# A change to a kernel

A Trainium2 kernel in raw Bass. Each change is traced through the code before it is run; then its result is given, and at the end why.

## The inputs

From the reference program:

~~~python
kernel_name = 'mk_gnn_preln_d1_gnn_r8_93fdd7'
_drawn_inputs = setup_inputs
def setup_inputs(seed: int=0):
    np.random.seed(seed)
    _w = jnp.asarray
    def _rec_inputs():
        import jax
        import jax.numpy as jnp
        _gk = jax.random.key(seed)
        x = -0.000202 + 1 * jax.random.normal(jax.random.fold_in(_gk, 1), (6250, 128), jnp.float32)
        _s = jax.random.randint(jax.random.fold_in(_gk, 2), (100000,), 0, 6250, jnp.int32)
        _d = jax.random.randint(jax.random.fold_in(_gk, 3), (100000,), 0, 6250, jnp.int32)
        _loop = jnp.arange(6250, dtype=jnp.int32)
        src = jnp.concatenate([_s, _d, _loop])
        dst = jnp.concatenate([_d, _s, _loop])
        _o = jnp.argsort(dst, stable=True)
        src = src[_o]
        dst = dst[_o]
        edge_type_3 = jax.random.randint(jax.random.fold_in(_gk, 12), (206250,), 0, 3, jnp.int32)
        node_type_3 = jax.random.randint(jax.random.fold_in(_gk, 13), (6250,), 0, 3, jnp.int32)
        return (x, src, dst, edge_type_3, node_type_3)
    x, src, dst, edge_type_3, node_type_3 = _rec_inputs()
    def _L0_gnn_setup():
        import jax, jax.numpy as jnp
        import numpy as np
        N_NODES = 6250
        N_EDGES = 100000
        D = 128
        T = 3
        NODE_IN = D + T * D
        key = jax.random.key(seed)
        ks = jax.random.split(key, 8)
        scale = 0.05
        return {'node_feature': jax.random.normal(ks[0], (N_NODES, D), jnp.float32), 'W_e': jax.random.normal(ks[1], (T, D, D), jnp.float32) * scale, 'b_e': jnp.zeros((T, D), jnp.float32), 'W_n': jax.random.normal(ks[2], (T, D, NODE_IN), jnp.float32) * scale, 'b_n': jnp.zeros((T, D), jnp.float32), 'edge_src': jax.random.randint(ks[3], (N_EDGES,), 0, N_NODES, jnp.int32), 'edge_dst': jax.random.randint(ks[4], (N_EDGES,), 0, N_NODES, jnp.int32), 'edge_type': jax.random.randint(ks[5], (N_EDGES,), 0, T, jnp.int32), 'node_type': jax.random.randint(ks[6], (N_NODES,), 0, T, jnp.int32)}
    _L0_gnn_all = _L0_gnn_setup()
    _L0_gnn_in = {k: v for k, v in _L0_gnn_all.items() if k in ('W_e', 'b_e', 'W_n', 'b_n')}
    del _L0_gnn_all
    return {'x': x, 'src': src, 'dst': dst, 'edge_type_3': edge_type_3, 'node_type_3': node_type_3, 'L0_gnn_W_e': _L0_gnn_in['W_e'], 'L0_gnn_b_e': _L0_gnn_in['b_e'], 'L0_gnn_W_n': _L0_gnn_in['W_n'], 'L0_gnn_b_n': _L0_gnn_in['b_n']}
def setup_inputs(seed=0):
    import zlib
    import numpy as np
    out = dict(_drawn_inputs(seed))
    spreads = {'L0_gnn_b_e': (0.0, 0.1), 'L0_gnn_b_n': (0.0, 0.1)}
    factors = {}
    for name, (base, spread) in spreads.items():
        noise = np.random.default_rng([zlib.crc32(name.encode()), seed]).standard_normal(out[name].shape)
        drawn = base * np.exp(spread * noise) if base else spread * noise
        out[name] = jnp.asarray(drawn.astype(out[name].dtype))
    for name, factor in factors.items():
        out[name] = (out[name] * factor).astype(out[name].dtype)
    return out
~~~

## The kernel

This version passes the check below. Parts that the changes do not touch are left out, as marked.

~~~python
import concourse.bass as bass
from concourse import mybir
from contextlib import ExitStack
F32 = mybir.dt.float32
I32 = mybir.dt.int32
BF16 = mybir.dt.bfloat16
F16 = mybir.dt.float16
ALU = mybir.AluOpType
ACT = mybir.ActivationFunctionType
AX_X = mybir.AxisListType.X
P = 128
T = 3
EPS = 1e-5
TPG = 4
GE = TPG * P
UN = 4
HN = 8
MN = 8
CHUNKS = (8, 24)
XB = 4
DEVIATE = (6, 18)
FAR = 1 << 20
PAD_SRC = 2666666
PAD_TYPE = -T * PAD_SRC
BATCHES = 22
BW = 2
WT = 15
WE = WT * P
LEAD = 4
SLOTS = 6
OFF = (0, 3, 9, 11)
WID = (8, 8, 7, 9)
WS = 9
MID = 9
WG = 20
D_OFF = (0, 4, 8, 12, 16, 20, 24, 29, 32, 35, 39, 43, 47, 51, 55)
D_WID = (9, 9, 8, 8, 8, 7, 7, 6, 7, 8, 8, 8, 8, 8, 9)
D_WS = 9
D_MID = 29
D_AT = 7
SL = 64
CUT = (0, 10, 20, 29, 39, 47, 55, 64)
UNITS = ((0, 1), (2, 3), (4, 5, 6))
OWN = ((0, 1, 2, 3), (5, 6, 7, 8), (10, 11, 12, 13, 14))
CROSS = (4, 9)
BG = BW * len(UNITS)
HALF = 64
LEFT = 32
HB = 49
HOTS = 3
WIDE = 8
WAKE = 10
MC = 7
SLOPE = 15.5
SLACK = 64
AHEAD = 72
def build(nc, x, src, dst, etype, ntype, w_e, b_e, w_n, b_n, out):
    N, D = x.shape
    E = src.shape[0]
    NB = -(-N // P)
    NF = N // P
    NR = N - NF * P
    NR16 = NR // 16 * 16
    G = -(-E // GE)
    GF = E // GE
    ER = E - GF * GE
    TD = T * D
    NW = BATCHES * BW
    E0 = E - NW * WE
    LR = LEAD + NW
    GD = -(-E0 // GE)
    NS = GD
    SF = E0 // GE
    SR = E0 - SF * GE
    PIECES = len(CUT) - 1
    NQ = T * BATCHES
    NA = LEFT + NB * P + SL
    NP = D // P + T
    SB_ = 2
    GB = SB_ + 1
    ES = SB_ * GE
    WC = (WT + 1) // 2
    EW = ES + WC * P
    JT = HB * D_WS
    COUNT = (P, GD - P)
    assert D == P and NR and ER and GF == G - 1 and NB == MC * 7 and NB == HB
    assert SF == GD - 1 and SR and LR <= HALF and LR % 16 == 0 and BW * SL <= 128 and max(D_WID) == D_WS and WT % 2 == 1
    assert HB * max(z - a for a, z in zip(CUT, CUT[1:])) <= 512 and CUT[-1] == SL
    assert 5 * EW <= T * NA and EW % 4 == 0 and OFF[-1] + WS == WG and D_OFF[-1] + D_WS == SL and T * JT < 2048
    assert LEFT >= D_MID and SLOPE * G * 1.0 <= N and P < GD <= 2 * P
    table = nc.dram_tensor("message_table", [NB * P, TD], F32, kind="Internal").ap()
    table_rows = table.rearrange("n (t d) -> (n t) d", t=T)
    kept_planes = nc.dram_tensor("kept_planes", [(T - 1) * MC, P, MC * 3 * D], BF16, kind="Internal").ap()
    own_hT = nc.dram_tensor("own_hT", [NB, D, P], F32, kind="Internal").ap()
    D0, D1 = 1, NS - 7
    def group_at(s):
        return NS - 1 - s
    DENSE = [("build", k) for k in range(BG)]
# ... lines 99 to 103 left out
    EARLY = BG
    SIZE = {"prod": 3, "finish": 9}
    BUILD_SIZE = (2, 2, 3)
    def size(piece):
        kind, i = piece
        return BUILD_SIZE[i % 3] if kind == "build" else SIZE[kind]
# ... lines 110 to 113 left out
        hand, at, room = {}, EARLY, 0.0
# ... lines 115 to 122 left out
    def touches(g, i):
        return SLOPE * g - SLACK - MID <= (i + 1) * P - 1 and SLOPE * g + AHEAD + WG > i * P
    def wide_touches(w, i):
        first = SLOPE / TPG * (E0 // P + w * WT)
        return first - SLACK - D_MID <= (i + 1) * P - 1 and first + AHEAD + SL > i * P
    def plan(hand):
        at = {i: s for s in range(D0, D1 + 1) for kind, i in hand[s] if kind == "prod"}
# ... lines 130 to 140 left out
    HAND = dealt([])
    for _ in range(6):
        HAND = dealt([f + 1 for f in plan(HAND)[4]])
    PROD_STEP, LAST, READY, ORDER, FIN = plan(HAND)
    def pieces(s):
        return HAND.get(s, [])
    LATE = [j for j in range(NB) if FIN[j] > LAST[NQ - 2] + 2]
    SECOND = LATE[1::2]
    def bank_last(j):
        return max([k for k in range(j) if (k in SECOND) == (j in SECOND)], default=None)
    STEPS = FIN[-1] + 3
    ADD_S, ADD_D, THROUGH = [], [], []
# ... lines 153 to 162 left out
    def sums_of(s):
        return [q for q in range(NQ) if LAST[q] + 1 == s]
    def turns_of(s):
        return [q for q in range(NQ) if LAST[q] + 1 == s]
    def adds_of(s):
        return [q for q in range(NQ) if LAST[q] + 2 == s]
    def fin_at(s):
        return [j for j in range(NB) if FIN[j] == s]
    SPLIT = (-1, -1, -1, 0, 0, 0, 2)
    def splits_at(s):
        return [m for m in range(MC) if SPLIT[m] == s]
    def kept_step(k):
        t, c = divmod(k, MC)
        a, z = (PROD_STEP[t * BATCHES * MC] if t else SPLIT[-1]) + 5, PROD_STEP[((t + 1) * BATCHES - 2) * MC]
        return a + (z - 6 - a) * c // (MC - 1)
    KEEP = [kept_step(k) for k in range((T - 1) * MC)]
    FETCH = [PROD_STEP[((k // MC + 1) * BATCHES - 1) * MC + k % MC] for k in range((T - 1) * MC)]
    def keeps_at(s):
        return [k for k in range((T - 1) * MC) if KEEP[k] == s]
    def fetches_at(s):
        return [k for k in range((T - 1) * MC) if FETCH[k] == s]
    with ExitStack() as ctx:
        def sb(name, shape, dt=F32):
            return ctx.enter_context(nc.sbuf_tensor(name, shape, dt))
        def sem(name):
            return ctx.enter_context(nc.semaphore(name))
# ... lines 189 to 194 left out
        def prep(a, k):
            return a[:, k * EW:(k + 1) * EW]
        def near(a):
            return a[:, 0:ES].rearrange("p (b j) -> p b j", b=SB_)
        def far(a):
            return a[:, ES:EW]
        e_src, e_dst, e_typ = (prep(flat, k).bitcast(I32) for k in range(3))
        e_rel, e_ok = (prep(flat, k) for k in (3, 4))
        e_idx = rows[:, 0:SB_, :, :].rearrange("p s u d -> p s (u d)")
        e_key = prep(mem, 0)
        FW = EW - ES
# ... lines 206 to 208 left out
        AB = HB * BW * SL
        KEPT = [u for own in OWN for u in own]
        JW = HB * sum(D_WID[u] for u in KEPT)
        JAT = {u: HB * sum(D_WID[v] for v in KEPT if v < u) for u in KEPT}
        JB = max(AB, NB * D)
        arena = sb("arena", [P, JB + -(-JW // 2)])
        counts = [arena[:, a * AB // 2:(a + 1) * AB // 2].bitcast(F16).rearrange("p (h c) -> p h c", h=HB)
                  for a in range(2)]
        jhot = arena[:, JB:].bitcast(BF16)
        xb = arena[:, 0:NB * D]
        wn_raw = arena[:, NB * D:NB * D + T * NP * D].rearrange("p (t i) -> p t i", t=T)
        lhot = sb("lhot", [P, len(KEPT), P], BF16)
        jmid = {u: sb(f"jmid{u}", [P, 2, HB * D_WID[u]], BF16) for u in CROSS}
        lmid = {u: sb(f"lmid{u}", [P, 2, P], BF16) for u in CROSS}
        onehot = sb("onehot", [P, 4, TPG, T * WS])
        iota_c = sb("iota_c", [P, 1])
        iota_j = sb("iota_j", [P, HB * D_WS], F16)
        iota_l = sb("iota_l", [P, P], F16)
        ident = sb("ident", [P, P])
        lo = sb("lo", [P, GB])
        mid = sb("mid", [P, GB])
        bound = sb("bound", [P, GB])
        all_ok = sb("all_ok", [P, 1])
        rest_row = sb("rest_row", [1, 1])
        idx = sb("idx", [P, NS, TPG], I32)
        key = sb("key", [P, GD, TPG], F16)
        jkey = sb("jkey", [P, NW, 2 * WC])
        lkey = sb("lkey", [P, NW, 2 * WC])
        col_s = sb("col_s", [1, -(-GD // 4) * 4], I32)
        col_d = sb("col_d", [1, BATCHES, 4], I32)
        flag = sb("flag", [1, 4], I32)
        we_raw = spare[:, 0:TD].rearrange("p (t i) -> p t i", t=T)
        bias = [spare[0:3, (1 + k) * TD:(2 + k) * TD] for k in range(2)]
        bias_p = spare[0:3, 3 * TD:5 * TD].rearrange("t (k o) -> t k o", k=2)
        bias_h = spare[0:3, 5 * TD:6 * TD].bitcast(BF16).rearrange("t (k o) -> t k o", k=2)
        nt_raw = spare[:, 7 * TD:7 * TD + P].bitcast(I32)
        nt_f = spare[:, 7 * TD + P:7 * TD + 2 * P]
        iota_p = spare[:, 7 * TD + 2 * P:7 * TD + 3 * P]
        e_aux = spare[:, 7 * TD + 3 * P:7 * TD + 5 * P].bitcast(I32)
        off_v = spare[:, 7 * TD + 5 * P:7 * TD + 5 * P + WC]
        upper = spare[:, 7 * TD + 5 * P + 2 * WC:7 * TD + 5 * P + 2 * WC + 1]
        wid_v = spare[:, 7 * TD + 5 * P + WC:7 * TD + 5 * P + 2 * WC]
        weT = sb("weT", [P, TD])
        wnT = sb("wnT", [P, NP, TD])
        be_all = sb("be_all", [P, TD], BF16)
        bn_all = sb("bn_all", [P, TD], BF16)
        ones = sb("ones", [P, P], BF16)
        pick = sb("pick", [3, 2])
        ntT = sb("ntT", [P, NB])
        mask = sb("mask", [P, T, NB])
        stats = sb("stats", [P, 4, 6])
        mv = sb("mv", [P, NB, 2])
        std = sb("std", [P, NB])
        rstd = sb("rstd", [P, NB])
        nbias = sb("nbias", [P, NB])
        eps = sb("eps", [P, 1])
        zero = sb("zero", [P, 1])
        warm = sb("warm", [P, 1])
        work = sb("work", [P, 3 * MC * D + 4 * D])
        msg = work[:, 0:4 * TD].rearrange("p (s t) -> p s t", s=4)
        more = rows[:, SB_:SLOTS, :, :].rearrange("p s u d -> p (s u d)")
        def msg_at(i):
            s = i % MN
            return msg[:, s, :] if s < UN else more[:, (s - UN) * TD:(s - UN + 1) * TD]
        h = work[:, 4 * TD:4 * TD + 4 * D].rearrange("p (s d) -> p s d", s=4)
        hT = work[:, 4 * TD + 4 * D:4 * TD + 12 * D].rearrange("p (s d) -> p s d", s=HN)
        st = [work[:, a * MC * D:(a + 1) * MC * D].rearrange("p (h d) -> p h d", h=MC) for a in range(3)]
        raw = st[0]
        made = work[:, MC * D:MC * D + MC * 3 * D // 2].bitcast(BF16).rearrange("p (h v d) -> p h v d", h=MC, v=3)
        hT_own = work[:, 3 * MC * D:3 * MC * D + 4 * D].rearrange("p (s d) -> p s d", s=4)
        fb_h_own = work[:, 0:D]
        fb_hT_own = work[:, D:2 * D]
        xr = sb("xr", [P, 4, D])
        slots = sb("slots", [BW * SL, 2, D])
        ps = [ctx.enter_context(nc.psum_tensor(f"ps{i}", [P, 512], F32)) for i in range(8)]
        psT = ps[0:2]
        psH = [ps[2], ps[3], ps[6], ps[7]]
        psE = ps[4:6]
        psS = ps[0]
        psI = ps[1]
        psB = ps[2:5]
        psQ = ps[5:7]
        psF = ps[7]
        def sums_bank(j):
            return psQ[(NQ - 2) % 2] if j in SECOND else psF
        edges_in = sem("edges_in")
        x_in = [sem(f"x_in{i}") for i in range(3)]
        we_in = sem("we_in")
        wn_in = sem("wn_in")
        bias_in = sem("bias_in")
        small_in = sem("small_in")
        zeroed = sem("zeroed")
        consts = sem("consts")
        windows = sem("windows")
        ident_ok = sem("ident_ok")
        types_ok = sem("types_ok")
        bias_ok = sem("bias_ok")
        pads = sem("pads")
        xpad = sem("xpad")
        dv = sem("dv")
        w_t = sem("w_t")
        w_c = sem("w_c")
        stat = sem("stat")
        var_ok = sem("var_ok")
        std_ok = sem("std_ok")
        norm_ok = sem("norm_ok")
        idx_ok = sem("idx_ok")
        key_ok = sem("key_ok")
        jkey_ok = sem("jkey_ok")
        low_ok = sem("low_ok")
        turn_t = sem("turn_t")
        turn_a = sem("turn_a")
        turn_d = sem("turn_d")
        ok_all = sem("ok_all")
        edge_done = sem("edge_done")
        ctl_ok = sem("ctl_ok")
        acc_zero = sem("acc_zero")
        h_ok = sem("h_ok")
        h_t = sem("h_t")
        hT_ok = sem("hT_ok")
        tab_mm = sem("tab_mm")
        tab_msg = [sem(f"tab_msg{i}") for i in range(UN)]
        tab_out = [sem(f"tab_out{i}") for i in range(MN)]
        landed = [sem(f"landed{i}") for i in range(SLOTS)]
        hot_ok = sem("hot_ok")
        grp_mm = sem("grp_mm")
        acc_add = sem("acc_add")
        m_in = [sem(f"m_in{i}") for i in range(3)]
        m_top = sem("m_top")
        m_rest = sem("m_rest")
        m_mid = sem("m_mid")
        m_low = sem("m_low")
        k_in = sem("k_in")
        k_top = sem("k_top")
        k_rest = sem("k_rest")
        k_mid = sem("k_mid")
        k_low = sem("k_low")
        k_out = sem("k_out")
        plane_in = [sem(f"plane_in{c}") for c in range(MC)]
        dhot_ok = sem("dhot_ok")
        d_build = sem("d_build")
        d_count = sem("d_count")
        d_prod = sem("d_prod")
        d_sum = sem("d_sum")
        d_turn = sem("d_turn")
        x_ld = [sem(f"x_ld{i}") for i in range(4)]
        o_st = [sem(f"o_st{i}") for i in range(4)]
        hT_out = [sem(f"hT_out{i}") for i in range(HN)]
        hT_ld = [sem(f"hT_ld{i}") for i in range(4)]
        fin_mm = sem("fin_mm")
        fin_part = sem("fin_part")
        fin_ok = sem("fin_ok")
        fb_free = sem("fb_free")
        fb_in = sem("fb_in")
        fb_go = sem("fb_go")
        fb_land = sem("fb_land")
        fb_hot = sem("fb_hot")
        fb_mm = sem("fb_mm")
        fb_add = sem("fb_add")
        fb_iota = sem("fb_iota")
        fb_zero = sem("fb_zero")
        fb_x = sem("fb_x")
        fb_h = sem("fb_h")
        fb_t = sem("fb_t")
        fb_hT = sem("fb_hT")
        fb_fin = sem("fb_fin")
        fb_part = sem("fb_part")
        fb_row = sem("fb_row")
        fb_out = sem("fb_out")
        fb_iw = arena[:, 0:TD]
        fb_one = arena[:, TD:TD + TPG * TD].rearrange("p (u w) -> p u w", u=TPG)
        fb_key = [arena[:, 5 * TD + k * TPG:5 * TD + (k + 1) * TPG] for k in range(2)]
        fb_raw = arena[:, 5 * TD + 4 * TPG:5 * TD + 7 * TPG].bitcast(I32).rearrange("p (a u) -> p a u", a=3)
        fb_idx = arena[:, 5 * TD + 3 * TPG:5 * TD + 4 * TPG].bitcast(I32)
        fb_stage = arena[:, 6 * TD:7 * TD].rearrange("p (t d) -> p t d", t=T)
        ROWS_OUT = [16 * len(range(s, NB, MN)) for s in range(MN)]
        SETS = "AAAAAADDDADADDA"
        IDX, LOW, KEY, PAIR, OK, TYP = 4, 6, 7, 9, 13, 14
        TURN_AT = (22, 24, 26, 28, 30, 32, 34, 36, 41, 42, 44, 45, 46)
        SHARED = 35
        ZEROES = -(-(T * NA - 5 * EW) // GE)
        EDGE_LOADS = 3 * 6 + 2
        G16 = (SF - P) // 16 * 16
        CUTS = (0,) + CHUNKS + (NB,)
        X_PARTS = -(-(NF - CHUNKS[1]) // XB)
        def blk(i):
            return slice(i * D, (i + 1) * D)
        def act_has(i):
            return i % 2 == 0 or i < SHARED
        def wide_keys(to, m):
            n = 2 * TPG
            b = (m - PAIR) // 2
            return (to[:, :, b * n:(b + 1) * n].rearrange("p w (c h) -> p c h w", h=2),
                    psE[m % 2][:, :].rearrange("p (c h w) -> p c h w", h=2, w=HALF)[:, :, :, LEAD:LR])
        def bank_of(i, p):
            return i // 3 * PIECES + p
        def set_sem(m):
            e = SETS[m]
            return turn_a if e == "A" else turn_d, SETS[:m + 1].count(e)
        block = ctx.enter_context(nc.Block())
        @block.sync
        def _(sp):
            def load_x_rows(a, b, c):
                sp.dma_start(xb[:, a * D:b * D],
                             x[a * P:b * P, :].rearrange("(b p) d -> p b d", p=P)).then_inc(x_in[c], 16)
            arrays = ((e_src, src), (e_typ, etype), (e_dst, dst))
            def first_groups(to, e0):
                sp.dma_start(near(to)[0:P, 0, :], e0[0:P * GE]
                             .rearrange("(r j) -> r j", j=GE)).then_inc(edges_in, 16)
            def more_groups(to, e0):
                sp.dma_start(near(to)[0:G16, 1, :], e0[P * GE:(P + G16) * GE]
                             .rearrange("(r j) -> r j", j=GE)).then_inc(edges_in, 16)
            def last_groups(to, e0):
                sp.dma_start(near(to)[G16:SF - P, 1, :], e0[(P + G16) * GE:SF * GE]
                             .rearrange("(r j) -> r j", j=GE)).then_inc(edges_in, 16)
                sp.dma_start(near(to)[SF - P:GD - P, 1, 0:SR], e0[SF * GE:E0]
                             .rearrange("(r j) -> r j", r=1)).then_inc(edges_in, 16)
            def dense_tiles(e0):
                return e0[E0 - LEAD * WE:E].rearrange("(w u j) -> w u j", u=WT, j=P)
            def dense_rows(to, e0):
                here = far(to).rearrange("p (c j) -> p c j", j=P)
                for h in range(2):
                    sp.dma_start(here[h * HALF:h * HALF + LR, 0:WC - h, :],
                                 dense_tiles(e0)[:, h:WT:2, :]).then_inc(edges_in, 16)
            for c in range(2):
                load_x_rows(CUTS[c], CUTS[c + 1], c)
# ... lines 435 to 440 left out
            for h in range(2):
                sp.dma_start(e_aux[h * HALF:h * HALF + LR, :].rearrange("w (a j) -> w a j", a=2),
                             dense_tiles(dst)[:, 0:D_AT + 1:D_AT, :]).then_inc(edges_in, 16)
            for a in arrays:
                last_groups(*a)
            for i in range(NB):
                sp.wait_ge(hT_ok, i + 1)
                sp.dma_start(own_hT[i, :, :], hT[:, i % HN, :]).then_inc(hT_out[i % HN], 16)
                sp.wait_ge(tab_msg[i % UN], i // UN + 1)
                sp.dma_start(table[i * P:(i + 1) * P, :], msg_at(i)).then_inc(tab_out[i % MN], 16)
                if i < X_PARTS:
                    a = CHUNKS[1] + i * XB
                    load_x_rows(a, min(a + XB, NF), 2)
                if i == X_PARTS:
                    sp.wait_ge(xpad, 1)
                    sp.dma_start(xb[0:NR16, NF * D:NB * D], x[NF * P:NF * P + NR16, :]).then_inc(x_in[2], 16)
                    sp.dma_start(xb[NR16:NR, NF * D:NB * D], x[NF * P + NR16:N, :]).then_inc(x_in[2], 16)
            for s in range(HN):
                sp.wait_ge(hT_out[s], 16 * len(range(s, NB, HN)))
            for s in range(MN):
                sp.wait_ge(tab_out[s], ROWS_OUT[s])
            def load_planes(m):
                if m >= 3:
                    sp.wait_ge(m_low, m - 2)
                sp.dma_start(st[m % 3][:, :, :], table[m * MC * P:(m + 1) * MC * P, 0:D]
                             .rearrange("(h p) d -> p h d", p=P)).then_inc(m_in[m % 3], 16)
            def load_raw(k):
                t, c = k // MC + 1, k % MC
                if k == 0:
                    sp.wait_ge(m_low, MC)
                else:
                    sp.wait_ge(k_low, k)
                sp.dma_start(raw[:, :, :], table[c * MC * P:(c + 1) * MC * P, t * D:(t + 1) * D]
                             .rearrange("(h p) d -> p h d", p=P)).then_inc(k_in, 16)
            def keep(k):
                sp.wait_ge(k_low, k + 1)
                sp.dma_start(kept_planes[k, :, :], made.rearrange("p h v d -> p (h v d)")).then_inc(k_out, 16)
            def fetch(k):
                t, c = k // MC + 1, k % MC
                sp.wait_ge(k_out, 16 * (k + 1))
                sp.wait_ge(d_prod, (t * BATCHES - 1) * MC + c + 1)
                sp.dma_start(planes[:, c * MC:(c + 1) * MC, :, :].rearrange("p h v d -> p (h v d)"),
                             kept_planes[k, :, :]).then_inc(plane_in[c], 16)
            def load_x(j):
                i = ORDER[j]
                if j >= 4:
                    sp.wait_ge(o_st[j % 4], 16 * (j // 4))
                n = min(P, N - i * P)
                sp.dma_start(xr[0:n, j % 4, :], x[i * P:i * P + n, :]).then_inc(x_ld[j % 4], 16)
                sp.dma_start(hT_own[:, j % 4, :], own_hT[i, :, :]).then_inc(hT_ld[j % 4], 16)
            def store(j):
                i = ORDER[j]
                sp.wait_ge(fin_ok, j + 1)
                n = min(P, N - i * P)
                sp.dma_start(out[i * P:i * P + n, :], xr[0:n, j % 4, :]).then_inc(o_st[j % 4], 16)
            for m in splits_at(-1):
                load_planes(m)
            for j in range(3):
                load_x(j)
            for m in splits_at(0):
                load_planes(m)
            for s in range(STEPS):
                for m in splits_at(s + 1):
                    load_planes(m)
                for k in keeps_at(s + 1):
                    load_raw(k)
                for k in keeps_at(s - 2):
                    keep(k)
                for j in fin_at(s - 2):
                    store(j)
                    if j + 3 < NB:
                        load_x(j + 3)
                for k in fetches_at(s):
                    fetch(k)
            for a in range(4):
                sp.wait_ge(o_st[a], 16 * len(range(a, NB, 4)))
        @block.gpsimd
        def _(pool):
            pool.iota(iota_p, [[1, P]], base=0, channel_multiplier=0,
                      allow_small_or_imprecise_dtypes=True).then_inc(consts, 1)
            pool.iota(iota_c[:, :], [[0, 1]], base=0, channel_multiplier=1,
                      allow_small_or_imprecise_dtypes=True).then_inc(consts, 1)
            pool.memset(xb[:, NF * D:NB * D], 0.0).then_inc(xpad, 1)
            pool.memset(e_src[:, GE:EW], PAD_SRC).then_inc(pads, 1)
            pool.memset(e_typ[:, GE:EW], PAD_TYPE).then_inc(pads, 1)
            pool.memset(e_aux, FAR)
            pool.memset(e_dst[:, GE:EW], FAR).then_inc(pads, 1)
            pool.iota(bound[:, 0:SB_], [[4 * P, SB_]], base=0, channel_multiplier=4,
                      allow_small_or_imprecise_dtypes=True).then_inc(consts, 1)
            pool.iota(bound[:, SB_:GB], [[0, 1]], base=E0 // P - LEAD * WT, channel_multiplier=WT,
                      allow_small_or_imprecise_dtypes=True).then_inc(consts, 1)
            pool.iota(iota_j[:, :], [[1, HB * D_WS]], base=1, channel_multiplier=0,
                      allow_small_or_imprecise_dtypes=True).then_inc(consts, 1)
            pool.iota(iota_l[:, :], [[1, P]], base=1, channel_multiplier=0,
                      allow_small_or_imprecise_dtypes=True).then_inc(consts, 1)
            for k in range(ZEROES):
                pool.wait_ge(h_ok, CHUNKS[0] + k + 1)
                a = 5 * EW + k * GE
                pool.memset(flat[:, a:min(a + GE, T * NA)], 0.0).then_inc(acc_zero, 1)
            for done, array in enumerate((1, 0, 3, 2, 4)):
                pool.wait_ge(edge_done, done + 1)
                for k in range(4):
                    a = array * EW + k * EW // 4
                    pool.memset(flat[:, a:a + EW // 4], 0.0).then_inc(acc_zero, 1)
            pool.wait_ge(turn_a, IDX + SB_)
            for s in range(MN):
                pool.wait_ge(tab_out[s], ROWS_OUT[s])
            for s in range(NS):
                if s >= SLOTS:
                    pool.wait_ge(grp_mm, s - (SLOTS - 1))
                for u in range(TPG):
                    pool.indirect_dma_start(
                        out=rows[:, s % SLOTS, u, :], out_offset=None, in_=table_rows,
                        in_offset=bass.IndirectOffsetOnAxis(ap=idx[:, group_at(s), u:u + 1], axis=0),
                    ).then_inc(landed[s % SLOTS], 16)
            pool.wait_ge(ctl_ok, 1)
            rest = pool.value_load(flag[0:1, 0:1], min_val=0, max_val=1)
            with pool.If(rest > 0):
                pool.wait_ge(d_prod, NQ * MC)
                pool.wait_ge(grp_mm, NS)
                pool.wait_ge(d_build, NQ * BW * PIECES)
                pool.iota(fb_iw, [[1, TD]], base=1, channel_multiplier=0,
                          allow_small_or_imprecise_dtypes=True).then_inc(fb_iota, 1)
                turns = pool.alloc_register("turns")
                pool.reg_mov(turns, 1)
                with pool.Fori(0, G) as r:
                    pool.wait_ge(fb_go, pool.snap(turns, min_val=1))
                    pool.reg_add(turns, turns, 1)
                    for u in range(TPG):
                        pool.indirect_dma_start(
                            out=rows[:, 0, u, :], out_offset=None, in_=table_rows,
                            in_offset=bass.IndirectOffsetOnAxis(ap=fb_idx[:, u:u + 1], axis=0),
                        ).then_inc(fb_land, 16)
        @block.tensor
        def _(pe):
            n = [0]
            def weight(a):
                if n[0] >= 2:
                    pe.wait_ge(w_c, n[0] - 1)
                pe.transpose(psT[n[0] % 2][:, 0:P], a, ident[:, :]).then_inc(w_t, 1)
                n[0] += 1
            pe.wait_ge(consts, 6)
            for k in range(WAKE):
                pe.matmul(psE[k % 2][:, 0:HB * WIDE], iota_l[:, :], iota_j[:, 0:HB * WIDE], start=True, stop=True)
            pe.wait_ge(ident_ok, 1)
            pe.wait_ge(we_in, 16)
            for t in range(T):
                weight(we_raw[:, t, :])
            def tr(i):
                pe.wait_ge(h_ok, i + 1)
                pe.transpose(psT[i % 2][:, 0:P], h[:, i % UN, :], ident[:, :]).then_inc(h_t, 1)
            def mm(i):
                s = i % UN
                if i >= UN:
                    pe.wait_ge(tab_msg[s], i // UN)
                if i == 0:
                    pe.wait_ge(hT_ok, 1)
                    pe.matmul(psH[s][:, 0:TD], hT[:, i % HN, :], weT[:, :], start=True, stop=False)
                    pe.wait_ge(bias_ok, 1)
                    pe.matmul(psH[s][:, 0:TD], ones[:, :], be_all[:, :], start=False, stop=True).then_inc(tab_mm, 1)
                    return
                pe.matmul(psH[s][:, 0:TD], ones[:, :], be_all[:, :], start=True, stop=False)
                pe.wait_ge(hT_ok, i + 1)
                pe.matmul(psH[s][:, 0:TD], hT[:, i % HN, :], weT[:, :], start=False, stop=True).then_inc(tab_mm, 1)
            def turn(m, n, cols):
                if m >= 2:
                    pe.wait_ge(*set_sem(m - 2))
                for u in range(n):
                    t = pe.transpose(psE[m % 2][:, u * P:(u + 1) * P], cols(u), ident[:, :])
                t.then_inc(turn_t, 1)
            def row(m, n, col):
                pe.wait_ge(*set_sem(m - 2))
                for b in range(n):
                    t = pe.matmul(psE[m % 2][0:1, b * P:(b + 1) * P], col(b), ident[:, :], start=True, stop=True)
                t.then_inc(turn_t, 1)
            def part(u):
                return slice(u * P, (u + 1) * P)
            pe.wait_ge(w_c, n[0])
            tr(0)
            for i in range(NB):
                if i + 1 < NB:
                    tr(i + 1)
                mm(i)
                if i in TURN_AT:
                    m = TURN_AT.index(i)
                    if m < IDX:
# ... lines 627 to 653 left out
            def gathered(s):
                pe.wait_ge(landed[s % SLOTS], 16 * TPG * (s // SLOTS + 1))
                pe.wait_ge(hot_ok, s + 1)
                if s >= 1:
                    pe.wait_ge(acc_add, ADD_S[s - 1])
                to = psS[:, 0:T * WG].rearrange("p (t w) -> p t w", t=T)
                for u in range(TPG):
                    m = pe.matmul(to[:, :, OFF[u]:OFF[u] + WS], rows[:, s % SLOTS, u, :],
                                  onehot[:, s % 4, u, :].rearrange("p (t w) -> p t w", t=T),
                                  start=(u == 0), stop=(u == TPG - 1), skip_group_check=True)
                m.then_inc(grp_mm, 1)
            def hots(i, u):
                if u in CROSS:
                    return lmid[u][:, i // 3 % 2, :], jmid[u][:, i // 3 % 2, :]
                return lhot[:, KEPT.index(u), :], jhot[:, JAT[u]:JAT[u] + HB * D_WID[u]]
# ... lines 669 to 698 left out
            def turn_slots(q):
                pe.wait_ge(d_sum, q + 1)
                pe.transpose(psQ[q % 2][:, 3 * D:3 * D + BW * SL], slots[:, q % 2, :],
                             ident[0:BW * SL, 0:BW * SL]).then_inc(d_turn, 1)
# ... lines 703 to 769 left out
            def weight(o, a):
                act.wait_ge(w_t, n[0] + 1)
                act.copy(o, psT[n[0] % 2][:, 0:a]).then_inc(w_c, 1)
                n[0] += 1
            def deviations(c):
                a, b = CUTS[c], CUTS[c + 1]
                act.wait_ge(var_ok, c + 1)
                act.activation(std[:, a:b], mv[:, a:b, 1], ACT.Sqrt, bias=eps[:, 0:1]).then_inc(std_ok, 1)
            def norm(i):
                act.activation(h[:, i % UN, :], xb[:, blk(i)], ACT.Relu, scale=rstd[:, i:i + 1],
                               bias=nbias[:, i:i + 1]).then_inc(h_ok, 1)
            def copy_t(i):
                act.wait_ge(h_t, i + 1)
                if i >= HN:
                    act.wait_ge(tab_mm, i - HN + 1)
                    act.wait_ge(hT_out[i % HN], 16 * (i // HN))
                act.copy(hT[:, i % HN, :], psT[i % 2][:, 0:P]).then_inc(hT_ok, 1)
            def relu(i):
                act.wait_ge(tab_mm, i + 1)
                if i >= MN:
                    act.wait_ge(tab_out[i % MN], 16 * (i // MN))
                act.activation(msg_at(i), psH[i % UN][:, 0:TD], ACT.Relu).then_inc(tab_msg[i % UN], 1)
            def take(m):
                act.wait_ge(turn_t, m + 1)
                if m < IDX:
                    act.copy(wnT[:, m, :], psE[m % 2][:, 0:TD]).then_inc(turn_a, 1)
                    return
                if m < LOW:
                    b = m - IDX
                    act.copy(idx[:, b * P:b * P + COUNT[b], :].rearrange("p g u -> p u g"),
                             psE[m % 2][:, :].rearrange("p (u g) -> p u g", u=TPG)[:, :, 0:COUNT[b]]).then_inc(turn_a, 1)
                    return
                act.copy(*wide_keys(jkey, m)).then_inc(turn_a, 1)
# ... lines 803 to 824 left out
            def counted(i):
                q, k = divmod(i, BG)
                if k == 0 and q >= 2:
                    act.wait_ge(d_prod, (q - 1) * MC)
                for p in UNITS[i % 3]:
                    m, n = bank_of(i, p), CUT[p + 1] - CUT[p]
                    a = k // 3 * SL + CUT[p]
                    act.wait_ge(d_build, m + 1)
                    act.copy(counts[q % 2][:, :, a:a + n],
                             psB[m % 3][:, 0:HB * n].rearrange("p (w h) -> p h w", w=n)).then_inc(d_count, 1)
            def plane_top(m):
                act.wait_ge(m_in[m % 3], 16 * (m // 3 + 1))
                act.copy(planes[:, m * MC:(m + 1) * MC, 0, :], st[m % 3][:, :, :]).then_inc(m_top, 1)
            def plane_mid(m):
                act.wait_ge(m_rest, m + 1)
                act.copy(planes[:, m * MC:(m + 1) * MC, 1, :], st[m % 3][:, :, :]).then_inc(m_mid, 1)
            def kept_top(k):
                act.wait_ge(k_in, 16 * (k + 1))
                if k == 0:
                    act.wait_ge(m_low, MC)
                else:
                    act.wait_ge(k_out, 16 * k)
                act.copy(made[:, :, 0, :], raw[:, :, :]).then_inc(k_top, 1)
            def kept_mid(k):
                act.wait_ge(k_rest, k + 1)
                act.copy(made[:, :, 1, :], raw[:, :, :]).then_inc(k_mid, 1)
# ... lines 851 to 894 left out
                def again(i, n, at):
                    act.wait_ge(fb_row, i + 1)
                    act.dma_start(xr[0:n, 0, :], x[at, :]).then_inc(fb_x, 16)
                    act.wait_ge(fb_x, i * 16 + 16)
                    act.activation(fb_h_own, xr[:, 0, :], ACT.Relu, scale=rstd[:, bass.ds(i, 1)],
                                   bias=nbias[:, bass.ds(i, 1)]).then_inc(fb_h, 1)
                    act.copy(fb_stage[:, :, :], nodes[:, :, bass.ds(i * P, P)])
                    act.wait_ge(fb_t, i + 1)
                    act.copy(fb_hT_own, psF[:, TD:TD + P]).then_inc(fb_hT, 1)
                    act.wait_ge(fb_row, i + 2)
                    act.dma_start(out[at, :], xr[0:n, 0, :]).then_inc(fb_out, 16)
                    act.wait_ge(fb_out, i * 16 + 16)
# ... lines 907 to 910 left out
        def _(dve):
            c = [0]
            def link(ins):
                c[0] += 1
                ins.then_inc(dv, 1)
                dve.wait_ge(dv, c[0])
# ... lines 917 to 923 left out
            for h in range(2):
                for n in range(WC):
                    u = min(2 * n + h, WT - 1)
                    dve.memset(off_v[h * HALF:(h + 1) * HALF, n:n + 1], float(D_OFF[u]))
                    m = dve.memset(wid_v[h * HALF:(h + 1) * HALF, n:n + 1], float(D_WID[u]))
            m.then_inc(windows, 1)
            dve.memset(bn_all[:, :], 0.0)
            dve.memset(col_s[:, :], 0)
            dve.memset(col_d[:, :, :], 0)
            dve.wait_ge(consts, 2)
            dve.tensor_scalar(ident[:, :], iota_p, iota_c[:, 0:1], None, ALU.is_equal).then_inc(ident_ok, 1)
            for k in range(2):
                link(dve.tensor_scalar(pick[:, k:k + 1], iota_c[0:3, 0:1], float(k + 1), -1.0, ALU.is_ge, ALU.mult))
            dve.wait_ge(consts, 4)
            link(dve.tensor_scalar(upper[:, :], iota_c[:, 0:1], float(HALF), float(WT * HALF), ALU.is_ge, ALU.mult))
            link(dve.tensor_tensor(bound[:, SB_:GB], bound[:, SB_:GB], upper[:, :], ALU.subtract))
            def three_rows(b, to):
                part, top = bias_p, bias_h
                left = bias[b]
                for k in range(2):
                    link(dve.tensor_copy(top[:, k, :], left))
                    link(dve.scalar_tensor_tensor(out=part[:, k, :], in0=top[:, k, :], scalar=pick[:, k:k + 1], in1=left,
                                                  op0=ALU.mult, op1=ALU.add))
                    left = part[:, k, :]
                return dve.tensor_copy(to, left)
            def sums(i):
                dve.bn_stats(stats[:, i % 4, :], xb[:, blk(i)]).then_inc(stat, 1)
            def moments(i):
                dve.wait_ge(stat, i + 1)
                return dve.bn_aggr(mv[:, i, :], stats[:, i % 4, :])
            def chunk_stats(a, b, whole=True):
                sums(a)
                for i in range(a, b):
                    if i + 1 < b:
                        sums(i + 1)
                    m = moments(i)
                if whole:
                    m.then_inc(var_ok, 1)
            def inverses(k):
                a, b = CUTS[k], CUTS[k + 1]
                dve.wait_ge(std_ok, k + 1)
                link(dve.reciprocal(rstd[:, a:b], std[:, a:b]))
                dve.scalar_tensor_tensor(out=nbias[:, a:b], in0=mv[:, a:b, 0], scalar=-1.0, in1=rstd[:, a:b],
                                         op0=ALU.mult, op1=ALU.mult).then_inc(norm_ok, 1)
            def relu(i):
                dve.wait_ge(tab_mm, i + 1)
                if i >= MN:
                    dve.wait_ge(tab_out[i % MN], 16 * (i // MN))
                dve.tensor_scalar(msg_at(i), psH[i % UN][:, 0:TD], 0.0, None, ALU.max).then_inc(tab_msg[i % UN], 1)
            dve.wait_ge(x_in[0], 16)
            chunk_stats(CUTS[0], CUTS[1])
            inverses(0)
            dve.wait_ge(bias_in, 32)
            three_rows(0, be_all[0:3, :]).then_inc(bias_ok, 1)
            dve.wait_ge(x_in[1], 16)
            chunk_stats(CUTS[1], CUTS[2])
            inverses(1)
            dve.wait_ge(x_in[2], 16 * (X_PARTS + 2))
            chunk_stats(CUTS[2], CUTS[3])
            def parts(a, u):
                return near(a)[:, :, u * P:(u + 1) * P]
            def tile(a, u):
                return far(a)[:, u * P:(u + 1) * P]
            def level(a):
                return a[:, 0:SB_].unsqueeze(2)
            dve.wait_ge(edges_in, 16 * EDGE_LOADS)
            dve.wait_ge(consts, 6)
            dve.wait_ge(windows, 1)
            dve.scalar_tensor_tensor(out=e_idx, in0=near(e_src), scalar=float(T), in1=near(e_typ),
                                     op0=ALU.mult, op1=ALU.add).then_inc(idx_ok, 1)
            dve.tensor_reduce(mid[:, 0:SB_], parts(e_dst, 2), AX_X, ALU.min)
            dve.tensor_reduce(mid[:, SB_:GB], e_aux[:, P:2 * P], AX_X, ALU.min)
            dve.tensor_reduce(lo[:, 0:SB_], near(e_dst), AX_X, ALU.min)
            link(dve.tensor_reduce(lo[:, SB_:GB], e_aux[:, 0:P], AX_X, ALU.min))
            inverses(2)
            dve.scalar_tensor_tensor(out=lo[:, 0:SB_], in0=mid[:, 0:SB_], scalar=float(MID), in1=lo[:, 0:SB_],
                                     op0=ALU.subtract, op1=ALU.min)
            link(dve.scalar_tensor_tensor(out=lo[:, SB_:GB], in0=mid[:, SB_:GB], scalar=float(D_MID), in1=lo[:, SB_:GB],
                                          op0=ALU.subtract, op1=ALU.min))
            dve.sem_inc(low_ok, 1)
            link(dve.tensor_scalar(bound[:, :], bound[:, :], SLOPE / 4, float(SLACK), ALU.mult, ALU.subtract))
            link(dve.tensor_tensor(mid[:, :], lo[:, :], bound[:, :], ALU.subtract))
            link(dve.tensor_scalar(mid[:, :], mid[:, :], float(SLACK + AHEAD), float(FAR), ALU.is_gt, ALU.mult))
            link(dve.tensor_tensor(bound[:, :], bound[:, :], mid[:, :], ALU.add))
            for u in range(TPG):
                dve.scalar_tensor_tensor(out=parts(e_rel, u), in0=parts(e_dst, u), scalar=float(OFF[u]),
                                         in1=level(lo).to_broadcast([P, SB_, P]),
                                         op0=ALU.subtract, op1=ALU.subtract)
            for u in range(WC):
                dve.scalar_tensor_tensor(out=tile(e_rel, u), in0=tile(e_dst, u), scalar=off_v[:, u:u + 1],
                                         in1=lo[:, SB_:GB].to_broadcast([P, P]), op0=ALU.subtract, op1=ALU.subtract)
            dve.tensor_tensor(near(e_key), near(e_dst), level(bound).to_broadcast([P, SB_, GE]), ALU.is_ge)
            link(dve.tensor_tensor(far(e_key), far(e_dst), bound[:, SB_:GB].to_broadcast([P, FW]), ALU.is_ge))
            dve.sem_inc(edge_done, 1)
            link(dve.scalar_tensor_tensor(out=e_ok, in0=e_rel, scalar=0.0, in1=e_key, op0=ALU.is_ge, op1=ALU.mult))
            for u in range(TPG):
                dve.scalar_tensor_tensor(out=parts(e_ok, u), in0=parts(e_rel, u), scalar=float(WID[u]),
                                         in1=parts(e_ok, u), op0=ALU.is_lt, op1=ALU.mult)
            for u in range(WC):
                m = dve.scalar_tensor_tensor(out=tile(e_ok, u), in0=tile(e_rel, u), scalar=wid_v[:, u:u + 1],
                                             in1=tile(e_ok, u), op0=ALU.is_lt, op1=ALU.mult)
            link(m)
            link(dve.scalar_tensor_tensor(out=near(e_key), in0=near(e_typ), scalar=float(WS),
                                          in1=near(e_rel), op0=ALU.mult, op1=ALU.add))
            dve.scalar_tensor_tensor(out=near(e_key), in0=near(e_key), scalar=1.0, in1=near(e_ok),
                                     op0=ALU.add, op1=ALU.mult).then_inc(key_ok, 1)
            link(dve.tensor_scalar(e_hi, far(e_src), 7, None, ALU.arith_shift_right))
            dve.scalar_tensor_tensor(out=e_jlo[:, 1, :], in0=e_hi, scalar=-float(P), in1=far(e_src),
                                     op0=ALU.mult, op1=ALU.add)
            link(dve.scalar_tensor_tensor(out=e_jlo[:, 0, :], in0=far(e_typ), scalar=float(JT), in1=e_hi,
                                          op0=ALU.mult, op1=ALU.add))
            dve.sem_inc(edge_done, 1)
            link(dve.scalar_tensor_tensor(out=e_jlo[:, 0, :], in0=far(e_rel), scalar=float(HB), in1=e_jlo[:, 0, :],
                                          op0=ALU.mult, op1=ALU.add))
            dve.sem_inc(edge_done, 1)
            link(dve.scalar_tensor_tensor(out=e_jlo[:, 0, :], in0=e_jlo[:, 0, :], scalar=1.0,
                                          in1=far(e_ok), op0=ALU.add, op1=ALU.mult))
            dve.sem_inc(jkey_ok, 1)
            three_rows(1, bn_all[0:3, :])
            shape = [P, TPG, T * WS]
            iota_n = psI[:, 0:P]
            iota_b = iota_n[:, 0:T * WS].unsqueeze(1).to_broadcast(shape)
            def hot(s):
                if s >= 4:
                    dve.wait_ge(grp_mm, s - 3)
                dve.tensor_tensor(onehot[:, s % 4, :, :], iota_b, key[:, group_at(s), :].unsqueeze(2).to_broadcast(shape),
                                  ALU.is_equal).then_inc(hot_ok, 1)
            def dense_hot(i):
                q, k = divmod(i, BG)
                t, b = divmod(q, BATCHES)
                w, kind = b * BW + k // 3, k % 3
                if i >= 3:
                    dve.wait_ge(d_build, bank_of(i - 3, UNITS[kind][-1]) + 1)
                def column_hot(to, u):
                    dve.tensor_scalar(to, iota_j[:, 0:HB * D_WID[u]], float(t * JT), jkey[:, w, u:u + 1],
                                      ALU.add, ALU.is_equal)
                numbers = iota_l[:, :] if i < 2 else iota_n
                for u in OWN[kind]:
                    column_hot(jhot[:, JAT[u]:JAT[u] + HB * D_WID[u]], u)
                if kind < 2:
                    u = CROSS[kind]
                    column_hot(jmid[u][:, i // 3 % 2, :], u)
                    dve.tensor_tensor(lmid[u][:, i // 3 % 2, :], numbers, lkey[:, w, u:u + 1].to_broadcast([P, P]),
                                      ALU.is_equal)
                u, n = OWN[kind][0], len(OWN[kind])
                at = KEPT.index(u)
                full = [P, n, P]
                dve.tensor_tensor(lhot[:, at:at + n, :], numbers.unsqueeze(1).to_broadcast(full),
                                  lkey[:, w, u:u + n].unsqueeze(2).to_broadcast(full),
                                  ALU.is_equal).then_inc(dhot_ok, 1)
            def taken(m, to, n):
                dve.wait_ge(turn_t, m + 1)
                return to.rearrange("p g u -> p u g"), psE[m % 2][:, :].rearrange("p (u g) -> p u g", u=TPG)[:, :, 0:n]
            def take_low():
                dve.wait_ge(turn_t, LOW + 1)
                got = psE[LOW % 2]
                dve.tensor_scalar(col_s[:, 0:GD], got[0:1, 0:GD], float(LEFT), None, ALU.add)
                dve.tensor_scalar(col_d[:, :, 0:BW], got[0:1, SB_ * P + LEAD:SB_ * P + LR].rearrange("p (b k) -> p b k", k=BW),
                                  float(LEFT), None, ALU.add).then_inc(turn_d, 1)
            def take_key(b):
                dve.tensor_copy(*taken(KEY + b, key[:, b * P:b * P + COUNT[b], :], COUNT[b])).then_inc(turn_d, 1)
            def take_low_bits(b):
                m = PAIR + 2 * b + 1
                dve.wait_ge(turn_t, m + 1)
                to, got = wide_keys(lkey, m)
                dve.tensor_scalar(to, got, 1.0, None, ALU.add).then_inc(turn_d, 1)
            relu(SHARED)
            link(dve.scalar_tensor_tensor(out=e_ok, in0=e_typ, scalar=0.0, in1=e_ok, op0=ALU.is_lt, op1=ALU.max))
            dve.sem_inc(edge_done, 1)
            relu(SHARED + 2)
            link(dve.tensor_reduce(all_ok[:, :], e_ok, AX_X, ALU.min))
            dve.sem_inc(ok_all, 1)
            dve.sem_inc(edge_done, 1)
            relu(SHARED + 4)
            take_low()
            take_key(0)
            relu(SHARED + 6)
            take_key(1)
            dve.wait_ge(turn_a, 1)
            own = wnT[:, 0, :].rearrange("p (t o) -> p t o", t=T)
            dve.tensor_tensor(own, own, ident[:, :].unsqueeze(1).to_broadcast([P, T, D]), ALU.add)
            relu(SHARED + 8)
            take_low_bits(0)
            dve.wait_ge(small_in, 32)
            dve.tensor_copy(nt_f, nt_raw).then_inc(types_ok, 1)
            relu(SHARED + 10)
            dve.wait_ge(turn_a, SETS[:PAIR + 1].count("A"))
            dve.wait_ge(turn_d, SETS[:PAIR + 2].count("D"))
            dense_hot(0)
            relu(SHARED + 12)
            take_low_bits(1)
            dve.wait_ge(turn_a, SETS[:PAIR + 3].count("A"))
            dve.wait_ge(turn_d, SETS[:PAIR + 4].count("D"))
            dense_hot(1)
            assert SHARED + 12 == NB - 2
            dve.wait_ge(turn_t, OK + 1)
            link(dve.tensor_reduce(rest_row[:, :], psE[OK % 2][0:1, 0:P], AX_X, ALU.min))
# ... lines 1121 to 1124 left out
            def at_col(reg, width):
                return bass.ds(dve.snap(reg, min_val=0, max_val=NA - width), width)
            def add_to(there, sums_, count):
                if count > 1:
                    dve.wait_ge(acc_add, count - 1)
                dve.tensor_tensor(there, sums_, there, ALU.add).then_inc(acc_add, 1)
            def add(s):
                g = group_at(s)
                if s == 0 or g % 4 == 3:
                    dve.load(cols, col_s[0:1, g - g % 4:g - g % 4 + 4])
                dve.wait_ge(grp_mm, s + 1)
                add_to(acc[:, :, at_col(cols[g % 4], WG)], psS[:, 0:T * WG].rearrange("p (t w) -> p t w", t=T), ADD_S[s])
            def dense_add(q):
                t, b = divmod(q, BATCHES)
                dve.load(dense_cols, col_d[0:1, b, :])
                dve.wait_ge(d_turn, q + 1)
                for k in range(BW):
                    add_to(acc[:, t, at_col(dense_cols[k], SL)], psQ[q % 2][:, 3 * D + k * SL:3 * D + (k + 1) * SL],
                           ADD_D[q] - BW + k + 1)
            def dense_sum(q):
                dve.wait_ge(d_prod, (q + 1) * MC)
                if q >= 2:
                    dve.wait_ge(d_turn, q - 1)
                dve.tensor_reduce(slots[:, q % 2, :], psQ[q % 2][0:BW * SL, 0:3 * D].rearrange("p (v d) -> p d v", v=3),
                                  AX_X, ALU.add).then_inc(d_sum, 1)
            def plane_rest(m):
                dve.wait_ge(m_top, m + 1)
                dve.tensor_tensor(st[m % 3][:, :, :], st[m % 3][:, :, :], planes[:, m * MC:(m + 1) * MC, 0, :],
                                  ALU.subtract).then_inc(m_rest, 1)
            def plane_low(m):
                dve.wait_ge(m_mid, m + 1)
                dve.tensor_tensor(planes[:, m * MC:(m + 1) * MC, 2, :], st[m % 3][:, :, :],
                                  planes[:, m * MC:(m + 1) * MC, 1, :], ALU.subtract).then_inc(m_low, 1)
            def kept_rest(k):
                dve.wait_ge(k_top, k + 1)
                dve.tensor_tensor(raw[:, :, :], raw[:, :, :], made[:, :, 0, :], ALU.subtract).then_inc(k_rest, 1)
            def kept_low(k):
                dve.wait_ge(k_mid, k + 1)
                dve.tensor_tensor(made[:, :, 2, :], raw[:, :, :], made[:, :, 1, :], ALU.subtract).then_inc(k_low, 1)
            def finish(j):
                i = ORDER[j]
                dve.wait_ge(x_ld[j % 4], 16 * (j // 4 + 1))
                dve.wait_ge(fin_mm, j + 1)
                for t in range(T):
                    if t:
                        dve.wait_ge(fin_part, (T - 1) * j + t)
                    dve.scalar_tensor_tensor(out=xr[:, j % 4, :], in0=sums_bank(j)[:, t * D:(t + 1) * D], scalar=mask[:, t, i:i + 1],
                                             in1=xr[:, j % 4, :], op0=ALU.mult, op1=ALU.add).then_inc(
                                                 fin_part if t < T - 1 else fin_ok, 1)
# ... lines 1174 to 1218 left out
            with dve.If(rest > 0):
# ... lines 1220 to 1249 left out
                dve.memset(fb_raw[:, 0, :], 0)
                dve.memset(fb_raw[:, 1, :], PAD_TYPE)
                dve.memset(fb_raw[:, 2, :], 0)
                dve.drain()
# ... lines 1254 to 1265 left out
_INS = ["x", "src", "dst", "edge_type_3", "node_type_3", "L0_gnn_W_e", "L0_gnn_b_e", "L0_gnn_W_n", "L0_gnn_b_n"]
def kernel(**inputs):
# ... lines 1268 to 1273 left out
    for name in _INS:
        a = _np.ascontiguousarray(inputs[name])
        arrays[f"in_{name}_dram"] = a
        args.append(nc.dram_tensor(f"in_{name}_dram", a.shape, _mybir.dt.from_np(a.dtype), kind="ExternalInput").ap())
    shape = _np.shape(inputs["x"])
    out = nc.dram_tensor("out_dram", shape, _mybir.dt.float32, kind="ExternalOutput").ap()
# ... lines 1280 to 1283 left out
~~~

## The check

Each version is built for the chip and then run in the instruction-level simulator with its race detector on. The run must end, and the outputs must be finite and agree with the reference within bounds. A version can fail by a data race, a semaphore race, a deadlock, NaN or inf, wrong values, a read of memory that it has not written, or a refusal by the build. The simulator fills memory that was never written with NaN and refuses most reads of bytes that still belong to an earlier tile. The race detector takes semaphore waits and drains, with what follows from them, as order. Queue order serves between TensorE's matmuls and transposes, except in the row-tile case below; on another engine it does not order a compute instruction's write after an earlier compute instruction's read, whatever the distance. It also counts as data races, when nothing orders them, two engines on one PSUM bank and 32-partition quadrant, reads included; two matmuls from different row tiles of one tiling mode into one bank and quadrant; and two Pool instructions in which different Q7 cores both read or both write the same 16 partitions, the cores being counted from each operand's start partition. A wait on an engine's compute instruction covers its earlier compute instructions. Most reads of SBUF or PSUM bytes last written under another tensor's name are refused, padding included.

## Change 1, to the kernel above

~~~diff
--- before.py
+++ after.py
@@ -300,6 +300,7 @@
         zeroed = sem("zeroed")
         consts = sem("consts")
         windows = sem("windows")
+        lead_ok = sem("lead_ok")
         ident_ok = sem("ident_ok")
         types_ok = sem("types_ok")
         bias_ok = sem("bias_ok")
@@ -533,6 +534,11 @@
                       allow_small_or_imprecise_dtypes=True).then_inc(consts, 1)
             pool.iota(iota_l[:, :], [[1, P]], base=1, channel_multiplier=0,
                       allow_small_or_imprecise_dtypes=True).then_inc(consts, 1)
+            pool.wait_ge(consts, 6)
+            pool.wait_ge(edges_in, 16 * EDGE_LOADS)
+            for h in range(2):
+                pool.memset(far(e_typ)[h * HALF:h * HALF + LEAD, :], PAD_TYPE).then_inc(lead_ok, 1)
+                pool.wait_ge(lead_ok, h + 1)
             for k in range(ZEROES):
                 pool.wait_ge(h_ok, CHUNKS[0] + k + 1)
                 a = 5 * EW + k * GE
@@ -1027,6 +1033,7 @@
                                           in1=near(e_rel), op0=ALU.mult, op1=ALU.add))
             dve.scalar_tensor_tensor(out=near(e_key), in0=near(e_key), scalar=1.0, in1=near(e_ok),
                                      op0=ALU.add, op1=ALU.mult).then_inc(key_ok, 1)
+            dve.wait_ge(lead_ok, 2)
             link(dve.tensor_scalar(e_hi, far(e_src), 7, None, ALU.arith_shift_right))
             dve.scalar_tensor_tensor(out=e_jlo[:, 1, :], in0=e_hi, scalar=-float(P), in1=far(e_src),
                                      op0=ALU.mult, op1=ALU.add)
~~~

### Trace

1. The hunks, in order.
- Hunk 1 adds the semaphore `lead_ok`.
- Hunk 2, on Pool after the last iota: waits `consts >= 6` and `edges_in >= 16 * EDGE_LOADS`, then two memsets of `far(e_typ)` with `PAD_TYPE`, on partitions 0:4 (h=0) and 64:68 (h=1). Each increments `lead_ok` and is followed by a wait for h+1.
- Hunk 3, on DVE: `wait_ge(lead_ok, 2)` before the `e_hi` shift.

2. Numbers. E = 206250, NW = 44, WE = 1920, E0 = 206250 − 84480 = 121770. LR = 48, ES = 1024, WC = 8, EW = 2048. `far(e_typ)` is columns 1024:2048 of array 1 of `flat`, viewed as I32. EDGE_LOADS = 20, so the wait is for 320.

3. Operand legality. SBUF int32 memset on Pool, value −7999998, the same value and view as `pool.memset(e_typ[:, GE:EW], PAD_TYPE)`. Start partitions 0 and 64, four partitions each. No new tensor name, no PSUM, one more semaphore. Nothing printed refuses it.

4. Can Pool hang at `edges_in >= 320`? Printed increments: per array 1 + 1 + 2 + 2 = 6, three arrays 18, plus two `e_aux` loads, 20. That matches EDGE_LOADS, and DVE already waits for the same full count. These loads are all issued before the `for i in range(NB)` loop on SP. The SP lines that call them (435 to 440) are left out. The Pool signals that precede the new wait (`pads` to 3, `xpad`, `consts` to 6) are issued before it. What now comes later is `acc_zero`, whose memsets wait on `h_ok` and `edge_done`; SP's printed edge loads do not wait on them. No cycle appears.

5. Semaphore race? 320 is the total, so only all twenty loads meet it. `lead_ok` goes 1, 2, from one engine, with a wait between. `consts >= 6` is the final value. Each wait has a single way of being met.

6. Writers before the new memsets. The earlier pad memset of `e_typ[:, 512:2048]` and the iotas precede the last `consts` increment, and a wait on an engine's compute instruction covers its earlier compute instructions: closed by `pool.wait_ge(consts, 6)`. The DMA `dense_rows` writes `here[h*64:h*64+48, ...]` and is covered by the `edges_in` wait. The second memset, counted from partition 64, follows `wait_ge(lead_ok, 1)`. The ZEROES memsets follow `wait_ge(lead_ok, 2)`. Pool against Pool is ordered on both sides.

7. DVE accesses before the new wait. The `e_idx` instruction reads `near(e_typ)`, columns 0:1024; so does the `e_key` instruction. The memsets write columns 1024:2048. The `e_rel`, `e_ok` and `e_key` work touches arrays 2, 3, 4 and `mem`. Bytes are disjoint from the memsets.

8. DVE reads after it. `in0=far(e_typ)` into `e_jlo[:, 0, :]` and `in0=e_typ` in the `is_lt`/`max` instruction both follow `dve.wait_ge(lead_ok, 2)`. Pool's later zeroing of array 1 waits `edge_done`, unchanged. TensorE's operands in `turn` are left out (627 to 653); SETS has 15 entries with TYP = 14, and `types_ok` follows the `nt_f` copy, which points to node types rather than `e_typ`.

9. Values. Which edges do partitions 0:4 and 64:68 hold? `dense_tiles` starts at `E0 - LEAD * WE`, so rows 0 to 3 are edges 114090 to 121769, below E0. These edges are also loaded in `near`, which covers 0:E0. The rows are duplicates of sparse edges.

10. Do those rows feed keys? `wide_keys` takes `[:, :, :, LEAD:LR]`, w = 4 to 47, from both halves. `take_low` takes `SB_ * P + LEAD:SB_ * P + LR`. Lead rows are dropped from `jkey`, `lkey` and `col_d`. On them `e_jlo[:, 0, :]` becomes −7999998 × 441 plus small terms (JT = 441), about −3.5e9, finite if fp32. The definition of `e_jlo` is left out (206 to 208). Padding partitions 48:64 and column block 7 of h=1 carry this same type through that instruction already. A transpose keeps the values per partition separate.

11. The flag. `e_ok = max(e_typ < 0, e_ok)` now gives 1 on lead rows. This can only move `rest` towards skipping the fallback. A lead row that failed its dense window would have raised it needlessly, since those edges are checked by their own `near` entries and handled by the gathers. A real failure in rows 4 to 47 or in `near` still lowers the minimum. `lo`, `mid` and `bound` read `e_dst` and `e_aux`, unchanged.

12. Weighing. No cycle, no ambiguous wait, and no output path from lead rows was found. The riskiest new access is the Pool write to `far(e_typ)` against DVE's read, closed by `dve.wait_ge(lead_ok, 2)`, and against the DMA, closed by the `edges_in` wait. The forecast is a pass.

Verdict before the run: it passes the check (chance of passing: 88 in 100).

### Result

The version passed the check. It also gave the right result on a Trainium2 chip.

## Why change 1 passed

A near version failed with a data race:

~~~text
RaceCondition: Serialization hazard (Pool instruction with Q7 core 4 writing SBUF partitions 64-79 then Pool instruction with Q7 core 0 writing SBUF partitions 64-79): the earlier instruction is Pool instruction #16 and engine Pool is only synchronized with Pool instructions through #12 when the current instruction issues; two Q7 cores both reading, or both writing, the same 16 SBUF partitions at the same time can corrupt data and hang the Pool engine (seen on trn2 hardware). Make the Pool engine wait for the earlier instruction's completion before it issues the current one.
Earlier instruction:
[cut]
~~~

From that version to this one:

~~~diff
--- before.py
+++ after.py
@@ -535,8 +535,9 @@
             pool.iota(iota_l[:, :], [[1, P]], base=1, channel_multiplier=0,
                       allow_small_or_imprecise_dtypes=True).then_inc(consts, 1)
+            pool.wait_ge(consts, 6)
             pool.wait_ge(edges_in, 16 * EDGE_LOADS)
             for h in range(2):
-                m = pool.memset(far(e_typ)[h * HALF:h * HALF + LEAD, :], PAD_TYPE)
-            m.then_inc(lead_ok, 1)
+                pool.memset(far(e_typ)[h * HALF:h * HALF + LEAD, :], PAD_TYPE).then_inc(lead_ok, 1)
+                pool.wait_ge(lead_ok, h + 1)
             for k in range(ZEROES):
                 pool.wait_ge(h_ok, CHUNKS[0] + k + 1)
@@ -1033,5 +1034,5 @@
             dve.scalar_tensor_tensor(out=near(e_key), in0=near(e_key), scalar=1.0, in1=near(e_ok),
                                      op0=ALU.add, op1=ALU.mult).then_inc(key_ok, 1)
-            dve.wait_ge(lead_ok, 1)
+            dve.wait_ge(lead_ok, 2)
             link(dve.tensor_scalar(e_hi, far(e_src), 7, None, ALU.arith_shift_right))
             dve.scalar_tensor_tensor(out=e_jlo[:, 1, :], in0=e_hi, scalar=-float(P), in1=far(e_src),
~~~

The easiest place to break was the new Pool memset of `far(e_typ)[h * HALF:h * HALF + LEAD, :]` at h=1, on partitions 64:68. The deciding rule comes from the check and the message: Q7 cores are counted from the operand's start partition, so this memset counts as core 0 writing partitions 64-79, while a 128-partition Pool write reaches them with core 4. Such a pair needs a wait. The Trainium skill, in "GPSIMD Engine Reference", agrees that consecutive Pool instructions are no barrier between cores.

The near version lacked `pool.wait_ge(consts, 6)`. Its message shows core 4 first and core 0 second. On trn2 this has been seen to corrupt data and hang the engine, as the message says; no chip run of the near version is shown. The earlier instruction, Pool #16, is not named; it is likely one of the full-width iotas or pad memsets before the hunk. `consts` reaches 6 only with the `iota_l` iota, and a wait on it covers every earlier Pool instruction.

`pool.wait_ge(lead_ok, h + 1)` closes the reverse order, before the full-width ZEROES memsets; a version with only that line missing was not run. `dve.wait_ge(lead_ok, 2)` orders the DVE reads of `far(e_typ)`, and the `edges_in` wait for 320 orders the DMA writes.

The trace in hindsight. Step 2 is false in placing `far(e_typ)` in array 1 of `flat`: `e_src, e_dst, e_typ = (prep(flat, k).bitcast(I32) for k in range(3))` makes `e_dst` array 1 and `e_typ` array 2. Step 7 carries the mix-up on with "arrays 2, 3, 4", where the work it lists touches, beside the reads of `near(e_typ)`, arrays 1, 3 and 4, and step 8 with the zeroing of "array 1". The conclusions stand: no DVE access before the new wait touches `far(e_typ)`, and the zeroing of array 2 waits for `edge_done` 4, which follows the last printed DVE read of `e_typ`. Step 6 decided it, closing both sides of the Pool memsets with `pool.wait_ge(consts, 6)` and the `lead_ok` waits; step 12 named the DVE read and the DMA as riskiest, not this Pool pair. Step 4 rested on left-out SP lines for the calls of the edge loads. Step 8 guessed from `types_ok` that TensorE's left-out `turn` operands do not read `e_typ`. Step 10 rested on the left-out definition of `e_jlo`. The run settles these doubts for the test's inputs: no hang, no race, finite and correct values.

To carry over. When a change adds a Pool write that starts at a partition other than 0, check that Pool waits on the completion of its earlier full-width writes, and waits on the new write before the next full-width one, even where the columns are disjoint.
